# A change to a kernel

A Trainium2 kernel in Tile. Each change is traced through the code before it is run; then its result is given, and at the end why.

## The inputs

From the reference program:

~~~python
kernel_name = 'mk_gnn_resnorm_d4_gnn_r8_89de73'
~~~

The reference program's inputs, by name, type and shape:

~~~text
x: float32 [12500, 64]
src: int32 [200000]
dst: int32 [200000]
edge_type_33: int32 [200000]
edge_weight1: float32 [200000, 1]
L0_gnn_relation_emb: float32 [32, 64]
L1_gnn_msg_W: float32 [2, 64, 129]
L1_gnn_msg_b: float32 [2, 64]
L1_gnn_gru_Wih: float32 [2, 192, 64]
L1_gnn_gru_bih: float32 [2, 192]
L1_gnn_gru_Whh: float32 [2, 192, 64]
L1_gnn_gru_bhh: float32 [2, 192]
L2_gnn_W1_l: float32 [64, 16]
L2_gnn_b1: float32 [16]
L2_gnn_W1_r: float32 [64, 16]
L2_gnn_W2_l: float32 [16, 64]
L2_gnn_b2: float32 [64]
L2_gnn_W2_r: float32 [16, 64]
L3_gnn_W1_l: float32 [128, 64]
L3_gnn_b1: float32 [128]
L3_gnn_W1_r: float32 [128, 64]
L3_gnn_W2_l: float32 [64, 128]
L3_gnn_b2: float32 [64]
L3_gnn_W2_r: float32 [64, 128]
~~~

## The kernel

This version passes the check below. Parts that the changes do not touch are left out, as marked.

~~~python
from contextlib import ExitStack
import numpy as np
import concourse.bass as bass
import concourse.tile as tile
from concourse import mybir
from concourse.bass import ds
from concourse.masks import make_identity
from concourse._compat import with_exitstack
F32 = mybir.dt.float32
BF16 = mybir.dt.bfloat16
I32 = mybir.dt.int32
I16 = mybir.dt.int16
AF = mybir.ActivationFunctionType
OP = mybir.AluOpType
# ... lines 15 to 17 left out
PSUM = bass.MemoryType.PSUM
DRAM = bass.MemoryType.DRAM
P = 128
# ... lines 21 to 24 left out
NP = NB * P
LAST = N - (NB - 1) * P
EP, EJ = 125, 1600
NREL = 33
G = 7
SB = 4 * G
# ... lines 31 to 37 left out
GB = 4
XW = D + 3
HW = D + 4
MIN_NORM = 1e-15
assert EP * EJ == E and VJ * VP == NT and VP <= P and NCH * CH == NB and EJ % SCAT == 0
F16 = mybir.dt.float16
GN = 2 * P
NG = NB // 2
WC = 36
WIN = WC * P
GA = 52
RC = 9
SMP = 8
NPAY = 6
# ... lines 52 to 58 stand in the diff
RW = D + 5
HN = D + 8
assert NB == 2 * NG and NG % HG == 0 and NG % IG == 0 and WC % RC == 0 and GA >= NG and EJ % SMP == 0
@with_exitstack
def general(ctx: ExitStack, tc: tile.TileContext, ins, out: bass.AP):
    nc = tc.nc
    vec, act, pool, pe = nc.vector, nc.scalar, nc.gpsimd, nc.tensor
    tt, ts, stt, copy = vec.tensor_tensor, vec.tensor_scalar, vec.scalar_tensor_tensor, vec.tensor_copy
    const = ctx.enter_context(tc.tile_pool(name="const", bufs=1))
    dram = ctx.enter_context(tc.tile_pool(name="dram", bufs=1, space=DRAM))
# ... lines 69 to 74 left out
    def weights(name, shape):
        t = const.tile(shape, F32, name=f"w_{name}")
        nc.sync.dma_start(out=t, in_=ins[name])
        return t
    rel = const.tile([NREL, D + 2], F32, name="rel")
    nc.sync.dma_start(out=rel[:, 0:D], in_=ins["rel"])
    msg_e = const.tile([P, 2, D], F32, name="msg_e")
    nc.sync.dma_start(out=msg_e, in_=ins["msg_e"].rearrange("t k f -> k t f"))
    msg_n = const.tile([XW, 2, D], F32, name="msg_n")
    nc.sync.dma_start(out=msg_n, in_=ins["msg_n"].rearrange("t k f -> k t f"))
    gru_i = const.tile([D + 1, 2, 3 * D], F32, name="gru_i")
    nc.sync.dma_start(out=gru_i, in_=ins["gru_i"].rearrange("t k f -> k t f"))
    gru_h = const.tile([XW, 2, 3 * D], F32, name="gru_h")
    nc.sync.dma_start(out=gru_h, in_=ins["gru_h"].rearrange("t k f -> k t f"))
    s1_w = weights("s1", [XW, 32])
    s2_w = weights("s2", [33, D])
# ... lines 91 to 94 left out
    nc.sync.dma_start(out=t2_b, in_=ins["t2_b"].to_broadcast([P, D]))
    meta_s = dram.tile([P * NT, 4], F32, name="meta_s")
    meta_d = dram.tile([P * NT, 2], F32, name="meta_d")
    blk_s = dram.tile([1, NT], I32, name="blk_s")
    blk_d = dram.tile([1, NT], I32, name="blk_d")
    with ExitStack() as st:
        sp = st.enter_context(tc.tile_pool(name="sort", bufs=1))
        sw = st.enter_context(tc.tile_pool(name="sort_w", bufs=2))
# ... lines 103 to 105 left out
        before = sp.tile([P, P], F32, name="before")
        pool.affine_select(out=before, in_=ones, compare_op=OP.is_gt, fill=0.0, base=0,
# ... lines 108 to 113 left out
        for k in ("src", "dst", "etype", "eweight"):
            keys[k] = sp.tile([EP, EJ], F32 if k == "eweight" else I32, name=f"k_{k}")
            nc.sync.dma_start(out=keys[k], in_=ins[k])
# ... lines 117 to 125 left out
        for key, other, meta, w, blk in (("src", "dst", meta_s, 4, blk_s), ("dst", "src", meta_d, 2, blk_d)):
            ki = keys[key]
# ... lines 128 to 140 left out
            for b in range(NB):
                junk = sw.tile([EP, EJ], BF16, name="junk")
                ts(junk, kb, float(b), None, OP.is_equal, OP.add, accum_out=cnt[:, b : b + 1])
# ... lines 144 to 156 left out
            tt(base, end, ntf, OP.subtract)
            stt(base, base, float(P), pre, OP.mult, OP.add)
            ts(base, base, 1.0, None, OP.subtract)
            ge = sp.tile([VP, VJ, NB], F32, name="ge")
            tt(ge, tile_no.unsqueeze(2).to_broadcast([VP, VJ, NB]),
               end[:VP].unsqueeze(1).to_broadcast([VP, VJ, NB]), OP.is_ge)
# ... lines 163 to 169 left out
            for b in range(NB):
                m = sw.tile([EP, EJ], I16, name="m")
                ts(m, kb, float(b), None, OP.is_equal)
                run = sw.tile([EP, EJ], F32, name="run")
                vec.tensor_tensor_scan(run, ones_e, m, base[:, b : b + 1], OP.mult, OP.add)
                vec.copy_predicated(slot, m, run)
# ... lines 176 to 181 left out
            stt(pos, lane, float(NT), si, OP.mult, OP.add)
            with tc.For_i(0, EJ, SCAT) as j:
# ... lines 184 to 188 left out
                for c in range(SCAT):
                    s = pool.indirect_dma_start(
                        out=meta[:, :], out_offset=bass.IndirectOffsetOnAxis(ap=pc[:, c : c + 1], axis=0),
# ... lines 192 to 243 left out
    def sum_rows(table, w, meta, mw, blk):
        vec.memset(acc[:, : NB * w], 0.0)
        with ExitStack() as st:
            wp = st.enter_context(tc.tile_pool(name="sum_w", bufs=4))
            pp = st.enter_context(tc.tile_pool(name="sum_p", bufs=4, space=PSUM))
            with tc.For_i(0, NT, TI) as i:
                used.clear()
                mt, bt, ix = load_tiles(wp, meta, mw, blk, i)
                for v0 in range(0, TI, G):
# ... lines 253 to 255 left out
                    oh = wp.tile([P, G, P], F32, name="oh")
# ... lines 257 to 271 left out
        act.activation(v, v, AF.Sqrt, bias=eps, scale=1.0 / D)
# ... lines 273 to 276 left out
    with tc.tile_pool(name="c0", bufs=2) as cp:
# ... lines 278 to 290 left out
    def hyper_nodes():
        table = dram.tile([NP, D + 2], F32, name="tab_h", bufs=2)
        with tc.tile_pool(name="hn", bufs=2) as cp:
# ... lines 294 to 310 left out
    def edge_coefficients(cp, T, HS, RS, dots):
        t_hd, t_tr = dots
        def new(name, pair=False):
            return cp.tile([P, 2, SB] if pair else [P, SB], F32, name=name)
        def both(a):
            return a.unsqueeze(1).to_broadcast([P, 2, SB])
        p2, a = new("p2"), new("a")
        copy(p2, HS[:, :, D + 2])
        copy(a, HS[:, :, D + 3])
        n2, s2 = new("n2", True), new("s2", True)
# ... lines 321 to 324 left out
        q1, f, fi = new("q1"), new("f"), new("fi")
# ... lines 326 to 328 left out
        hd = new("hd", True)
# ... lines 330 to 332 left out
        sc, ni = new("sc", True), new("ni", True)
# ... lines 334 to 336 left out
        y2, xy = new("y2", True), new("xy", True)
# ... lines 338 to 341 left out
        den = new("den", True)
# ... lines 343 to 346 left out
        A, B, D1 = new("A", True), new("B", True), new("D1", True)
# ... lines 348 to 366 left out
        X2 = new("X2", True)
        ts(X2, D1, -1.0, 1.0, OP.mult, OP.add)
        den = new("den1")
# ... lines 370 to 377 left out
        m2 = new("m2")
        tt(m2, c2, D1[:, 1, :], OP.mult)
        ts(m2, m2, -1.0, 1.0, OP.mult, OP.add)
        rt = new("rt", True)
# ... lines 382 to 385 left out
        sq = new("sq", True)
        act.activation(sq, rt, AF.Sqrt)
        vec.reciprocal(sq, sq)
        proj = new("proj")
# ... lines 390 to 394 left out
        uh, ut, ur = new("uh"), new("ut"), new("ur")
# ... lines 396 to 409 left out
        den = new("den1")
# ... lines 411 to 415 left out
        wh = new("wh")
# ... lines 417 to 439 left out
        large = cp.tile([P, SB], I16, name="large")
# ... lines 441 to 453 left out
        lg = new("lg")
# ... lines 455 to 464 left out
    def hyper_hop(table):
        w = D + 2
        vec.memset(acc, 0.0)
        with ExitStack() as st:
            wp = st.enter_context(tc.tile_pool(name="hop_w", bufs=2))
            cp = st.enter_context(tc.tile_pool(name="hop_c", bufs=1))
            pp = st.enter_context(tc.tile_pool(name="hop_p", bufs=1, space=PSUM))
            with tc.For_i(0, NT, TI) as i:
                used.clear()
                mt, bt, ix = load_tiles(wp, meta_s, 4, blk_s, i)
                for s0 in range(0, TI, SB):
                    T = wp.tile([P, SB, D + 2], F32, name="T")
                    HS = wp.tile([P, SB, HW], F32, name="HS")
                    RS = wp.tile([P, SB, D + 2], F32, name="RS")
                    oh = wp.tile([P, SB, P], F32, name="oh")
                    t_hd = wp.tile([P, 2, SB], F32, name="t_hd")
                    t_tr = wp.tile([P, SB], F32, name="t_tr")
                    for g0 in range(0, SB, G):
# ... lines 483 to 498 left out
                        ph = pp.tile([P, G, HW], F32, name="ph")
                        pr = pp.tile([P, G, D + 2], F32, name="pr")
# ... lines 501 to 512 left out
                    wh, wt, wr = edge_coefficients(cp, T, HS, RS, (t_hd, t_tr))
# ... lines 514 to 534 left out
    for hop in range(2):
        hyper_hop(hyper_nodes())
        av = acc_of(D + 2)
        with tc.tile_pool(name="c1", bufs=2) as cp:
# ... lines 539 to 563 left out
    for r in range(2):
# ... lines 565 to 569 left out
        with ExitStack() as st:
            wp = st.enter_context(tc.tile_pool(name="gru_w", bufs=2))
            pp = st.enter_context(tc.tile_pool(name="gru_p", bufs=1, space=PSUM))
            for b0, n in groups():
# ... lines 574 to 589 left out
                at = wp.tile([D + 1, GB, P], F32, name="at")
# ... lines 591 to 608 left out
    with tc.tile_pool(name="c2", bufs=2) as cp:
# ... lines 610 to 613 left out
    with ExitStack() as l2:
# ... lines 615 to 618 left out
        with ExitStack() as st:
            wp = st.enter_context(tc.tile_pool(name="s1_w", bufs=2))
            pp = st.enter_context(tc.tile_pool(name="s1_p", bufs=2, space=PSUM))
# ... lines 622 to 627 left out
                py = pp.tile([P, GB, 32], F32, name="py")
# ... lines 629 to 647 left out
        with ExitStack() as st:
            wp = st.enter_context(tc.tile_pool(name="s2_w", bufs=2))
            pp = st.enter_context(tc.tile_pool(name="s2_p", bufs=2, space=PSUM))
# ... lines 651 to 656 left out
                py = pp.tile([P, GB, D], F32, name="py")
# ... lines 658 to 667 left out
    with ExitStack() as st:
        wp = st.enter_context(tc.tile_pool(name="t_w", bufs=2))
        pp = st.enter_context(tc.tile_pool(name="t_p", bufs=2, space=PSUM))
        for b0, n in groups():
# ... lines 672 to 683 left out
            ph = pp.tile([P, GB, P], F32, name="ph")
# ... lines 685 to 696 left out
    with tc.tile_pool(name="c3", bufs=2) as cp:
# ... lines 698 to 717 left out
def fast(ctx: ExitStack, tc: tile.TileContext, ins, out: bass.AP, flag):
    nc = tc.nc
    vec, act, pool, pe = nc.vector, nc.scalar, nc.gpsimd, nc.tensor
    tt, ts, stt, copy = vec.tensor_tensor, vec.tensor_scalar, vec.scalar_tensor_tensor, vec.tensor_copy
    const = ctx.enter_context(tc.tile_pool(name="const", bufs=1))
    dram = ctx.enter_context(tc.tile_pool(name="dram", bufs=1, space=DRAM))
# ... lines 724 to 729 left out
    iota_p = iota("iota_p", [P, 2], [[P, 2]], mult=1)
# ... lines 731 to 734 left out
    slc = const.tile([P, NG, NG], F16, name="slc")
    d_cols = dram.tile([P, NG, NG], F16, name="d_cols")
    wgt = dram.tile([P, NG, NG], F32, name="wgt")
    hop_rows = dram.tile([NG, NS, 3, HG, P], F16, name="hop_rows")
# ... lines 739 to 742 left out
    with ExitStack() as st:
        sp = st.enter_context(tc.tile_pool(name="sort", bufs=1))
        begin = sp.tile([1, NG], I32, name="begin")
        with ExitStack() as pre:
            sw = pre.enter_context(tc.tile_pool(name="list", bufs=1))
# ... lines 748 to 762 left out
            at = sw.tile([1, NG], F32, name="at")
# ... lines 764 to 783 left out
        wp = st.enter_context(tc.tile_pool(name="bk_w", bufs=2))
        pp = st.enter_context(tc.tile_pool(name="bk_p", bufs=1, space=PSUM))
# ... lines 786 to 796 left out
        later = fixed("later", [WC, WC, P], BF16)
# ... lines 798 to 808 left out
        for b in range(NG):
            at = nc.sync.value_load(begin[0:1, b : b + 1], min_val=0, max_val=EP * EJ - WIN)
# ... lines 811 to 825 left out
            pr = pp.tile([P, WC // RC, 512], F32, name="pr")
# ... lines 827 to 874 left out
            if k == IG - 1:
                bs = slice(b + 1 - IG, b + 1)
                nc.sync.dma_start(out=wgt[:, :, bs], in_=ws)
                for i, r in enumerate((hr[:NG], hr[NG:], yr)):
                    nc.sync.dma_start(out=hop_rows[:, b // IG, i, :, :], in_=r)
# ... lines 880 to 885 left out
        ts(sums[:, 0:1], high, float(P), None, OP.is_gt)
# ... lines 887 to 889 left out
        both = fixed("both", [1, 2], F32)
        copy(both, pf)
        ts(both[:, 1:2], both[:, 1:2], float(EP * EJ), None, OP.not_equal)
        tt(both[:, 0:1], both[:, 0:1], both[:, 1:2], OP.add)
        copy(flag, both[:, 0:1])
    def rows(t):
        return t.rearrange("(b p) w -> p b w", p=P)
    x_in = ins["x"]
# ... lines 898 to 906 left out
    def split(cp, o, x, w):
# ... lines 908 to 910 left out
        tt(r, x, o[:, :, 0:w], OP.subtract)
        act.copy(o[:, :, w : 2 * w], r)
        tt(o[:, :, 2 * w : 3 * w], r, o[:, :, w : 2 * w], OP.subtract)
    def layer_norm(cp, o, y):
# ... lines 915 to 918 left out
        tt(y, y, s.unsqueeze(2).to_broadcast([P, n, D]), OP.subtract)
# ... lines 920 to 923 left out
        act.activation(v, v, AF.Sqrt, bias=eps, scale=1.0 / D)
        vec.reciprocal(v, v)
        tt(o, y, v.unsqueeze(2).to_broadcast([P, n, D]), OP.mult)
# ... lines 927 to 931 left out
    hk = hops.enter_context(tc.tile_pool(name="hop_k", bufs=1))
    HE = slice(3, 3 + D)
    iota_r = hk.tile([P, GN, HG], F16, name="iota_r")
    pool.iota(iota_r, pattern=[[1, GN], [0, HG]], base=0, channel_multiplier=0, allow_small_or_imprecise_dtypes=True)
    relx = hk.tile([P, TW], BF16, name="relx")
    iota_f = hk.tile([P, 1], F32, name="iota_f")
    nident = hk.tile([P, P], BF16, name="nident")
    ts(nident, ident, -1.0, None, OP.mult)
    tabx = hk.tile([P, NB, 3 * TW], BF16, name="tabx")
    with ExitStack() as st:
        cp = st.enter_context(tc.tile_pool(name="c0", bufs=2))
        rel = cp.tile([P, 1, TW], F32, name="rel", bufs=1)
        vec.memset(rel, 0.0)
        nc.sync.dma_start(out=rel[:NREL, 0, 3:], in_=ins["rel"])
# ... lines 946 to 949 left out
        ts(n_rel, rel[:, 0, 1:2], MIN_NORM**2, None, OP.max)
        act.activation(rel[:, 0, 0:1], n_rel, AF.Sqrt)
        vec.reciprocal(rel[:, 0, 2:3], rel[:, 0, 0:1])
        rx = cp.tile([P, 1, 3 * TW], BF16, name="rx", bufs=1)
        split(cp, rx, rel, TW)
        vec.memset(relx, 0.0)
        for i in range(3):
            nc.sync.dma_start(out=relx[i * NREL : (i + 1) * NREL, :], in_=rx[:NREL, 0, i * TW : (i + 1) * TW])
        copy(iota_f, iota_p[:, 0:1])
        for at, by in ((NREL, NREL), (2 * NREL, NREL), (3 * NREL, 1000)):
            n_rel = cp.tile([P, 1], F32, name="n_rel")
            ts(n_rel, iota_p[:, 0:1], float(at), -float(by), OP.is_ge, OP.mult)
            tt(iota_f, iota_f, n_rel, OP.add)
    def hyper_nodes(res):
        table = dram.tile([NP, TW], F32, name="tab_h", bufs=2)
        heads = dram.tile([NP, 3 * RW], BF16, name="heads", bufs=2)
        with tc.tile_pool(name="hn", bufs=2) as cp:
            H = cp.tile([P, NB, HN], F32, name="H", bufs=1)
            for c, cs in chunks():
                t = cp.tile([P, CH, D], F32, name="t")
                if res is None:
                    load_x(t, c)
                    copy(H[:, cs, HE], t)
                else:
                    nc.sync.dma_start(out=t, in_=rows(res)[:, cs, :])
# ... lines 975 to 979 left out
            ts(s, H[:, :, 1], MIN_NORM**2, None, OP.max)
            n = cp.tile([P, NB], F32, name="n", bufs=1)
            act.activation(n, s, AF.Sqrt)
            copy(H[:, :, 0], n)
            act.activation(s, n, AF.Tanh)
            vec.reciprocal(n, n)
            copy(H[:, :, 2], n)
            nc.sync.dma_start(out=rows(table), in_=H[:, :, 0:TW])
# ... lines 988 to 994 left out
            ts(s, s, MIN_NORM, None, OP.max)
            copy(H[:, :, D + 6], s)
            vec.reciprocal(s, s)
            copy(H[:, :, D + 7], s)
            for c, cs in chunks():
                hx = cp.tile([P, CH, 3 * RW], BF16, name="hx")
                split(cp, hx, H[:, cs, 3:], RW)
                split(cp, tabx[:, cs, :], H[:, cs, 0:TW], TW)
                nc.sync.dma_start(out=rows(heads)[:, cs, :], in_=hx)
        return table, heads
    def mean_direction(cp, o, t, cs):
        tt(o, t, dinv[:, cs].unsqueeze(2).to_broadcast([P, CH, D]), OP.mult)
        q = cp.tile([P, CH, D], F32, name="q")
        act.activation(q, o, AF.Square)
        s = cp.tile([P, CH], F32, name="md_s")
        vec.tensor_reduce(s, q, AX.X, OP.add)
        ts(s, s, 1e-24, None, OP.max)
# ... lines 1012 to 1152 stand in the diff
            wp = st.enter_context(tc.tile_pool(name="hop_w", bufs=2))
            cp = st.enter_context(tc.tile_pool(name="hop_c", bufs=1))
            pp = st.enter_context(tc.tile_pool(name="hop_p", bufs=2, space=PSUM))
            st.enter_context(tc.manual_schedule(engines={PE, DVE, mybir.EngineType.Activation, mybir.EngineType.Pool}))
            head, T, HS, RS, cols, coef, wx, mx, ps, gen, pm, oh = ({} for _ in range(12))
            def front(n):
                k, g = divmod(n, NS)
                if g == 0:
                    head[k] = wp.tile([P, 2, 3 * RW], BF16, name="hx")
                    nc.sync.dma_start(out=head[k], in_=rows(heads)[:, 2 * k : 2 * k + 2, :])
                    if extra:
                        wk = wp.tile([P, NG], F32, name="wk")
                        nc.sync.dma_start(out=wk, in_=wgt[:, k, :])
                        wx[k] = wp.tile([P, NG, 4], BF16, name="wx", bufs=4)
                        pool.tensor_copy(wx[k][:, :, 0], wk)
                        pool.tensor_tensor(wk, wk, wx[k][:, :, 0], OP.subtract)
# ... lines 1169 to 1201 stand in the diff
                act.copy(HS[n], ph)
                act.copy(T[n], pt)
                act.copy(RS[n], pr)
            def dots(n):
                k, g = divmod(n, NS)
                s = slice(g * HG, (g + 1) * HG)
                if g == 0:
                    cols[k] = (wp.tile([P, 2, HT, 3], F32, name="nn"), wp.tile([P, HT, 5], F32, name="hc"),
                               wp.tile([P, 2, HT], F32, name="hd"), wp.tile([P, HT], F32, name="t_tr"))
                nn, hc, hd, t_tr = cols[k]
# ... lines 1212 to 1215 left out
                q = wp.tile([P, 3, HG, D], F32, name="q", bufs=1)
# ... lines 1217 to 1219 left out
                for i, o in enumerate((hd[:, 0, s], hd[:, 1, s], t_tr[:, s])):
                    vec.tensor_reduce(o, q[:, i], AX.X, OP.add)
                    yield
            def weigh_tails(n):
                k, g = divmod(n, NS)
                c = coef[k][1][:, g * HG : (g + 1) * HG].unsqueeze(2).to_broadcast([P, HG, D])
                tt(T[n][:, :, 3:], T[n][:, :, 3:], c, OP.mult)
                yield
            def weigh(n, rels):
                k, g = divmod(n, NS)
                x = RS[n][:, :, 3:] if rels else HS[n][:, :, 0:D]
                for t in range(HG):
                    act.mul(x[:, t, :], x[:, t, :], coef[k][2 * rels][:, g * HG + t : g * HG + t + 1])
            def add(n):
                pm[n] = pp.tile([P, HG, D], F32, name="pm")
                for i, x in enumerate((HS[n][:, :, 0:D], RS[n][:, :, 3:], T[n][:, :, 3:])):
                    pe.matmul(pm[n], ident, x, start=i == 0, stop=i == 2, skip_group_check=True)
                del HS[n], T[n], RS[n]
            def part(n, i):
                if i == 0:
                    mx[n] = wp.tile([P, HG, w], BF16, name="mx")
                x = pm[n] if i == 2 else pm[n].bitcast(BF16).rearrange("p g (d h) -> p g d h", h=2)[:, :, :, 1]
                act.activation(mx[n][:, :, i * D : (i + 1) * D], x, AF.Relu)
            def less(n, i):
                pe.matmul(pm[n], nident, mx[n][:, :, i * D : (i + 1) * D], start=False, stop=True, skip_group_check=True)
            def onehots(n):
                k, g = divmod(n, NS)
# ... lines 1247 to 1255 stand in the diff
                    ps[k] = pp.tile([P, 2, w], F32, name="ps", bufs=1)
                for t in range(HG):
                    for q in range(2):
                        pe.matmul(ps[k][:, q, :], oh[n][:, q * P : (q + 1) * P, t], mx[n][:, t, :],
                                  start=g + t + q == 0, stop=g * HG + t == HT - 1, skip_group_check=True)
                del mx[n], pm[n], oh[n]
            def finish(k):
                parts = wp.tile([P, 2, w], F32, name="parts", bufs=1)
# ... lines 1264 to 1269 left out
                ks = slice(2 * k, 2 * k + 2)
                nc.sync.dma_start(out=rows(res)[:, ks, :], in_=t)
                if extra:
                    x = parts[:, :, 3 * D :]
                    pool.tensor_tensor(x[:, :, 1], x[:, :, 1], x[:, :, 2], OP.add)
                    pool.tensor_tensor(wc[:, ks, 0], x[:, :, 0], x[:, :, 1], OP.add)
                    pool.tensor_copy(wc[:, ks, 1], x[:, :, 3])
            def chain(*gens):
# ... lines 1278 to 1298 stand in the diff
            for s in range(n_all + lag_m + 3):
                def has(lag):
                    return 0 <= s - lag < n_all
                fr = front(s) if has(0) else None
                def more():
                    if fr is not None:
                        next(fr, None)
# ... lines 1306 to 1312 stand in the diff
                    bulk.append(onehots(s - lag_m))
                if has(lag_d):
                    bulk.append(dots(s - lag_d))
                if has(lag_m + 2) and (s - lag_m - 2) % NS == NS - 1:
                    bulk.append(finish((s - lag_m - 2) // NS))
                bulk = chain(*bulk)
                k, g = divmod(s - lag_d - NS, NS)
                if 0 <= k < NG and g < len(PLAN):
                    if g == 0:
                        gen[k] = edge_coefficients(cp, *cols[k])
                    for _ in phases(k, *PLAN[g]):
                        next(bulk, None)
                for _ in bulk:
# ... lines 1326 to 1330 left out
                    weigh(s - lag_w, 0)
                if has(lag_m):
                    part(s - lag_m, 1)
                more()
                if has(lag_m):
                    less(s - lag_m, 1)
                if has(lag_w):
# ... lines 1338 to 1343 stand in the diff
                if has(lag_w):
                    add(s - lag_w)
            assert not (gen or pm or mx or HS)
    res = None
# ... lines 1348 to 1354 stand in the diff
    hops.close()
    keep = ctx.enter_context(tc.tile_pool(name="keep", bufs=1))
    def weights(name, shape):
        t = keep.tile(shape, F32, name=f"w_{name}")
        nc.sync.dma_start(out=t, in_=ins[name])
        return t
    msg_e = keep.tile([P, 2, D], F32, name="msg_e")
    nc.sync.dma_start(out=msg_e, in_=ins["msg_e"].rearrange("t k f -> k t f"))
    msg_n = keep.tile([XW, 2, D], F32, name="msg_n")
    nc.sync.dma_start(out=msg_n, in_=ins["msg_n"].rearrange("t k f -> k t f"))
    gru_i = keep.tile([D + 1, 2, 3 * D], F32, name="gru_i")
    nc.sync.dma_start(out=gru_i, in_=ins["gru_i"].rearrange("t k f -> k t f"))
    gru_h = keep.tile([XW, 2, 3 * D], F32, name="gru_h")
    nc.sync.dma_start(out=gru_h, in_=ins["gru_h"].rearrange("t k f -> k t f"))
    s1_w = weights("s1", [XW, 32])
    s2_w = weights("s2", [33, D])
# ... lines 1371 to 1374 left out
    nc.sync.dma_start(out=t2_b, in_=ins["t2_b"].to_broadcast([P, D]))
    X = keep.tile([P, NB, XW], F32, name="X")
    H = keep.tile([P, NB, XW], F32, name="H")
    with tc.tile_pool(name="c1", bufs=2) as cp:
        for c, cs in chunks():
# ... lines 1380 to 1384 left out
            nc.sync.dma_start(out=r, in_=rows(res)[:, cs, :])
            e = cp.tile([P, CH, D], F32, name="e")
            mean_direction(cp, e, r, cs)
            stt(e, e1, 0.5, e, OP.mult, OP.add)
            stt(e, t, 0.25, e, OP.mult, OP.add)
# ... lines 1390 to 1394 left out
    tabs = ctx.enter_context(tc.tile_pool(name="tabs", bufs=1))
    PG = 2 * HG
    iota_r = tabs.tile([P, GN, PG], F16, name="iota_r")
    pool.iota(iota_r, pattern=[[1, GN], [0, PG]], base=0, channel_multiplier=0, allow_small_or_imprecise_dtypes=True)
    dlc = tabs.tile([P, NG, NG], F16, name="dlc")
    nc.sync.dma_start(out=dlc, in_=d_cols)
    acc = tabs.tile([P, NB, D + 1], F32, name="acc")
    xs = tabs.tile([P, NB, 3 * D], BF16, name="xs")
    def table_of(x, w):
        with tc.tile_pool(name="split", bufs=2) as cp:
            for c, cs in chunks():
                split(cp, xs[:, cs, :], x[:, cs, :], w)
    def sum_pass(name, g_rows, s_cols, w, extra=0):
        wx = 3 * w + extra
        nj = min(HG, 512 // wx)
        with ExitStack() as st:
            wp = st.enter_context(tc.tile_pool(name=f"{name}_w", bufs=2))
            pp = st.enter_context(tc.tile_pool(name=f"{name}_p", bufs=2, space=PSUM))
            with tc.For_i(0, NG, IG) as i:
                sc = wp.tile([P, IG, NG], F16, name="sc", bufs=1)
                copy(sc, s_cols[:, ds(i, IG), :])
                parts = wp.tile([P, IG, 2, wx], F32, name="parts", bufs=1)
                pend, jobs = [], []
                def scatter(last=False):
                    while len(pend) > (0 if last else 1):
                        js, gb = pend.pop(0)
# ... lines 1421 to 1426 left out
                def flush():
# ... lines 1428 to 1430 left out
                    pend.append((list(jobs), gb))
                    jobs.clear()
                    scatter()
                for k in range(IG):
                    ps = pp.tile([P, 2, wx], F32, name="ps")
                    for j0 in range(0, NG, PG):
                        n = min(PG, NG - j0)
                        row = wp.tile([P, PG, P], F16, name="row", bufs=4)
                        nc.sync.dma_start(out=row[:, :n, :], in_=g_rows[ds(i + k, 1), j0 : j0 + n, :].rearrange(
                            "o g p -> o (g p)").to_broadcast([P, n * P]))
                        o = wp.tile([P, 2, PG, P], BF16, name="o")
                        for q in range(2):
                            ts(o[:, q, :n, :], row[:, :n, :], iota_p[:, q : q + 1], None, OP.is_equal)
                        s = wp.tile([P, GN, PG], BF16, name="s")
                        tt(s[:, :, :n], iota_r[:, :, :n], sc[:, k, j0 : j0 + n].unsqueeze(1).to_broadcast([P, GN, n]),
                           OP.is_equal)
                        for j in range(j0, j0 + n):
                            if not jobs:
                                pg = pp.tile([P, nj, wx], F32, name="pg", bufs=4)
                            for q in range(2):
                                pe.matmul(pg[:, len(jobs), :], o[:, q, j - j0, :], xs[:, 2 * j + q, 0:wx],
                                          start=q == 0, stop=q == 1)
                            jobs.append((k, j, s, ps))
# ... lines 1454 to 1462 left out
                if extra:
# ... lines 1464 to 1466 left out
    for r in range(2):
        cur = X if r == 0 else H
        table_of(cur[:, :, 0:D], D)
        sum_pass(f"gs{r}", d_rows, slc, D)
        av = acc[:, :NB, 0:D]
        with ExitStack() as st:
            wp = st.enter_context(tc.tile_pool(name="gru_w", bufs=2))
            pp = st.enter_context(tc.tile_pool(name="gru_p", bufs=1, space=PSUM))
            for b0, n in groups():
# ... lines 1476 to 1478 left out
                tt(u[:, :n, D:], cur[:, bs, 0:D], cur[:, bs, D + 1 : D + 2].to_broadcast([P, n, D]), OP.mult)
# ... lines 1480 to 1491 left out
                at = wp.tile([D + 1, GB, P], F32, name="at")
# ... lines 1493 to 1510 left out
    with tc.tile_pool(name="c2", bufs=2) as cp:
# ... lines 1512 to 1515 left out
    with ExitStack() as l2:
# ... lines 1517 to 1519 left out
        with ExitStack() as st:
            wp = st.enter_context(tc.tile_pool(name="s1_w", bufs=2))
            pp = st.enter_context(tc.tile_pool(name="s1_p", bufs=2, space=PSUM))
# ... lines 1523 to 1528 left out
                py = pp.tile([P, GB, 32], F32, name="py")
# ... lines 1530 to 1548 left out
        with ExitStack() as st:
            wp = st.enter_context(tc.tile_pool(name="s2_w", bufs=2))
            pp = st.enter_context(tc.tile_pool(name="s2_p", bufs=2, space=PSUM))
# ... lines 1552 to 1557 left out
                py = pp.tile([P, GB, D], F32, name="py")
# ... lines 1559 to 1566 left out
    with ExitStack() as st:
        wp = st.enter_context(tc.tile_pool(name="t_w", bufs=2))
        pp = st.enter_context(tc.tile_pool(name="t_p", bufs=2, space=PSUM))
        for b0, n in groups():
# ... lines 1571 to 1582 left out
            ph = pp.tile([P, GB, P], F32, name="ph")
# ... lines 1584 to 1595 left out
    with tc.tile_pool(name="c3", bufs=2) as cp:
# ... lines 1597 to 1634 left out
def kernel(**inputs):
# ... lines 1636 to 1638 left out
    arrays, ins = {}, {}
    for name, a in _layout(inputs).items():
        a = np.ascontiguousarray(a)
        arrays[f"in_{name}_dram"] = a
        ins[name] = nc.dram_tensor(f"in_{name}_dram", a.shape, mybir.dt.from_np(a.dtype), kind="ExternalInput").ap()
# ... lines 1644 to 1648 left out
~~~

## The check

Each version is built for the chip and then run in the instruction-level simulator with its race detector on. The run must end, and the outputs must be finite and agree with the reference within bounds. A version can fail by a data race, a semaphore race, a deadlock, NaN or inf, wrong values, a read of memory that it has not written, or a refusal by the build. The simulator fills memory that was never written with NaN and refuses most reads of bytes that still belong to an earlier tile. Tile gives a tile its slot at its first write; tiles of one tag take their slots in the order in which the code first writes them, while other ready work may be reordered; a deadlock over slots is found when the kernel is built. The race detector takes semaphore waits and drains, with what follows from them, as order. Queue order serves between TensorE's matmuls and transposes, except in the row-tile case below; on another engine it does not order a compute instruction's write after an earlier compute instruction's read, whatever the distance. It also counts as data races, when nothing orders them, two engines on one PSUM bank and 32-partition quadrant, reads included; two matmuls from different row tiles of one tiling mode into one bank and quadrant; and two Pool instructions in which different Q7 cores both read or both write the same 16 partitions, the cores being counted from each operand's start partition. A wait on an engine's compute instruction covers its earlier compute instructions. Most reads of SBUF or PSUM bytes last written under another tensor's name are refused, padding included.

## Change 1, to the kernel above

~~~diff
--- before.py
+++ after.py
@@ -52,7 +52,7 @@
 HG = 7
 HT = NG
 NS = HT // HG
-PLAN = ((1, 99), (1, 22), (1, 99), (1, 24), (1, 99), (2, 99))
+PLAN = ((1, 99), (1, 20), (1, 99), (1, 24), (1, 99), (2, 99))
 RING = NS + len(PLAN) + 3
 IG = 7
 TW = D + 3
@@ -1012,141 +1012,174 @@
         act.activation(s, s, AF.Sqrt)
         vec.reciprocal(s, s)
         tt(o, o, s.unsqueeze(2).to_broadcast([P, CH, D]), OP.mult)
+    def in_order(todo):
+        def part(a):
+            return a.tensor.name, a.offset, a.offset + sum((n - 1) * s for s, n in a.ap[1:])
+        def meet(xs, ys):
+            return any(p[0] == q[0] and p[1] <= q[2] and q[1] <= p[2] for p in map(part, xs) for q in map(part, ys))
+        n = len(todo)
+        needs = [[i for i in range(j) if meet(todo[i][2], todo[j][3] + todo[j][2]) or meet(todo[i][3], todo[j][2])]
+                 for j in range(n)]
+        depth = [1] * n
+        for j in reversed(range(n)):
+            for i in needs[j]:
+                depth[i] = max(depth[i], depth[j] + 1)
+        at, res = {}, []
+        while len(res) < n:
+            can = [j for j in range(n) if j not in at and all(i in at for i in needs[j])]
+            late = {j: max((at[i] for i in needs[j]), default=-9) for j in can}
+            j = max(can, key=lambda j: (todo[j][1], min(len(res) - late[j], 3), depth[j], -j))
+            at[j] = len(res)
+            res.append(todo[j][0:2])
+        return res
     def edge_coefficients(cp, nn, hc, hd, t_tr):
+        todo = [[]]
         def new(name, pair=False):
             return cp.tile([P, 2, HT] if pair else [P, HT], F32, name=name)
         def both(a):
             return a.unsqueeze(1).to_broadcast([P, 2, HT])
+        def wait():
+            todo.append([])
+        def later(do, on_act=False):
+            def record(out, *args, **kw):
+                ins = [a for a in args if isinstance(a, bass.AP)]
+                todo[-1].append((lambda: do(out, *args, **kw), on_act, [out], ins))
+            return record
+        tt, ts, stt = later(vec.tensor_tensor), later(vec.tensor_scalar), later(vec.scalar_tensor_tensor)
+        reciprocal, activation = later(vec.reciprocal), later(act.activation, True)
+        copy_predicated = later(vec.copy_predicated)
         n2, s2, ni = nn[:, :, :, 0], nn[:, :, :, 1], nn[:, :, :, 2]
         p2, a, q1, f0, fi = (hc[:, :, k] for k in range(5))
-        w = new("w", True)
-        yield tt(w, n2, both(fi), OP.mult)
+        w = new("w1", True)
+        tt(w, n2, both(fi), OP.mult)
         sc = new("sc", True)
-        act.activation(sc, w, AF.Tanh)
-        yield tt(hd, hd, both(a), OP.mult)
-        yield "wait"
-        yield tt(sc, sc, ni, OP.mult)
+        activation(sc, w, AF.Tanh)
+        tt(hd, hd, both(a), OP.mult)
+        wait()
+        tt(sc, sc, ni, OP.mult)
         y2, xy = new("y2", True), new("xy", True)
-        yield tt(y2, sc, sc, OP.mult)
-        yield tt(y2, y2, s2, OP.mult)
-        yield stt(xy, sc, 2.0, hd, OP.mult, OP.mult)
+        tt(y2, sc, sc, OP.mult)
+        tt(y2, y2, s2, OP.mult)
+        stt(xy, sc, 2.0, hd, OP.mult, OP.mult)
         den = new("den", True)
-        yield tt(den, y2, both(p2), OP.mult)
-        yield stt(den, xy, 1.0, den, OP.add, OP.add)
-        yield ts(den, den, MIN_NORM, None, OP.max)
-        yield vec.reciprocal(den, den)
+        tt(den, y2, both(p2), OP.mult)
+        stt(den, xy, 1.0, den, OP.add, OP.add)
+        ts(den, den, MIN_NORM, None, OP.max)
+        reciprocal(den, den)
         A, B, N1 = new("A", True), new("B", True), new("N1", True)
-        yield stt(A, xy, 1.0, y2, OP.add, OP.add)
-        yield tt(A, A, den, OP.mult)
-        yield tt(den, den, both(q1), OP.mult)
-        yield tt(B, den, sc, OP.mult)
-        yield stt(N1, y2, 1.0, den, OP.subtract, OP.mult)
+        stt(A, xy, 1.0, y2, OP.add, OP.add)
+        tt(A, A, den, OP.mult)
+        tt(den, den, both(q1), OP.mult)
+        tt(B, den, sc, OP.mult)
+        stt(N1, y2, 1.0, den, OP.subtract, OP.mult)
         u, z = new("u"), new("z")
-        w = new("w", True)
-        yield tt(w, hd, B, OP.mult)
-        yield tt(u, A[:, 1, :], p2, OP.mult)
-        yield tt(u, u, w[:, 1, :], OP.add)
-        yield tt(u, u, A[:, 0, :], OP.mult)
-        yield tt(z, A[:, 1, :], w[:, 0, :], OP.mult)
-        yield tt(u, u, z, OP.add)
-        yield tt(z, B[:, 0, :], B[:, 1, :], OP.mult)
-        yield tt(z, z, t_tr, OP.mult)
-        yield tt(u, u, z, OP.add)
-        yield ts(u, u, 2.0, 1.0, OP.mult, OP.add)
+        w = new("w2", True)
+        tt(w, hd, B, OP.mult)
+        tt(u, A[:, 1, :], p2, OP.mult)
+        tt(u, u, w[:, 1, :], OP.add)
+        tt(u, u, A[:, 0, :], OP.mult)
+        tt(z, A[:, 1, :], w[:, 0, :], OP.mult)
+        tt(u, u, z, OP.add)
+        tt(z, B[:, 0, :], B[:, 1, :], OP.mult)
+        tt(z, z, t_tr, OP.mult)
+        tt(u, u, z, OP.add)
+        ts(u, u, 2.0, 1.0, OP.mult, OP.add)
         X2 = new("X2", True)
-        yield ts(X2, N1, 1.0, None, OP.add)
-        den = new("den1")
-        yield tt(den, X2[:, 0, :], X2[:, 1, :], OP.mult)
-        yield tt(den, den, u, OP.add)
-        yield ts(den, den, MIN_NORM, None, OP.max)
-        yield vec.reciprocal(den, den)
+        ts(X2, N1, 1.0, None, OP.add)
+        den = new("dena")
+        tt(den, X2[:, 0, :], X2[:, 1, :], OP.mult)
+        tt(den, den, u, OP.add)
+        ts(den, den, MIN_NORM, None, OP.max)
+        reciprocal(den, den)
         rt = new("rt", True)
-        yield tt(z, N1[:, 0, :], N1[:, 1, :], OP.mult)
-        yield stt(z, z, -1.0, den, OP.mult, OP.mult)
-        yield ts(rt[:, 0, :], z, 1.0, MIN_NORM**2, OP.add, OP.max)
-        yield stt(z, t_tr, 2.0, s2[:, 0, :], OP.mult, OP.add)
-        yield tt(z, z, s2[:, 1, :], OP.add)
-        yield ts(rt[:, 1, :], z, 1e-24, None, OP.max)
+        tt(z, N1[:, 0, :], N1[:, 1, :], OP.mult)
+        stt(z, z, -1.0, den, OP.mult, OP.mult)
+        ts(rt[:, 0, :], z, 1.0, MIN_NORM**2, OP.add, OP.max)
+        stt(z, t_tr, 2.0, s2[:, 0, :], OP.mult, OP.add)
+        tt(z, z, s2[:, 1, :], OP.add)
+        ts(rt[:, 1, :], z, 1e-24, None, OP.max)
         sq = new("sq", True)
-        act.activation(sq, rt, AF.Sqrt)
-        yield tt(u, u, X2[:, 1, :], OP.add)
-        yield "wait"
-        yield vec.reciprocal(sq, sq)
+        activation(sq, rt, AF.Sqrt)
+        tt(u, u, X2[:, 1, :], OP.add)
+        wait()
+        reciprocal(sq, sq)
         proj = new("proj")
-        yield ts(proj, sq[:, 0, :], 1.0 - 0.004, 1.0, OP.mult, OP.min)
-        yield tt(den, den, proj, OP.mult)
+        ts(proj, sq[:, 0, :], 1.0 - 0.004, 1.0, OP.mult, OP.min)
+        tt(den, den, proj, OP.mult)
         cc = new("cc", True)
-        yield tt(cc[:, 0, :], u, den, OP.mult)
-        yield tt(cc[:, 1, :], N1[:, 0, :], den, OP.mult)
-        yield tt(A, A, cc, OP.mult)
+        tt(cc[:, 0, :], u, den, OP.mult)
+        tt(cc[:, 1, :], N1[:, 0, :], den, OP.mult)
+        tt(A, A, cc, OP.mult)
         uh = new("uh")
-        yield tt(uh, A[:, 0, :], A[:, 1, :], OP.subtract)
+        tt(uh, A[:, 0, :], A[:, 1, :], OP.subtract)
         U = new("U", True)
-        yield tt(U, B, cc, OP.mult)
-        yield tt(proj, proj, proj, OP.mult)
+        tt(U, B, cc, OP.mult)
+        tt(proj, proj, proj, OP.mult)
         m2 = new("m2")
-        yield tt(m2, rt[:, 0, :], proj, OP.mult)
+        tt(m2, rt[:, 0, :], proj, OP.mult)
         e = new("e")
-        w = new("w", True)
-        yield tt(w, U, hd, OP.mult)
-        yield tt(e, uh, p2, OP.mult)
-        yield tt(e, e, w[:, 0, :], OP.add)
-        yield tt(e, e, w[:, 1, :], OP.subtract)
-        yield ts(e, e, -2.0, 1.0, OP.mult, OP.add)
-        den = new("den1")
-        yield tt(den, p2, m2, OP.mult)
-        yield tt(den, den, e, OP.add)
-        yield ts(den, den, MIN_NORM, None, OP.max)
-        yield vec.reciprocal(den, den)
-        yield tt(e, e, m2, OP.add)
+        w = new("w3", True)
+        tt(w, U, hd, OP.mult)
+        tt(e, uh, p2, OP.mult)
+        tt(e, e, w[:, 0, :], OP.add)
+        tt(e, e, w[:, 1, :], OP.subtract)
+        ts(e, e, -2.0, 1.0, OP.mult, OP.add)
+        den = new("denb")
+        tt(den, p2, m2, OP.mult)
+        tt(den, den, e, OP.add)
+        ts(den, den, MIN_NORM, None, OP.max)
+        reciprocal(den, den)
+        tt(e, e, m2, OP.add)
         wh = cp.tile([P, HT], F32, name="wh", bufs=2)
-        yield tt(wh, q1, uh, OP.mult)
-        yield tt(wh, wh, e, OP.subtract)
-        w = new("w", True)
-        yield tt(w, U, both(q1), OP.mult)
-        yield tt(hd, hd, w, OP.mult)
-        yield tt(e, hd[:, 0, :], hd[:, 1, :], OP.subtract)
-        yield tt(z, wh, p2, OP.mult)
-        yield stt(z, e, 2.0, z, OP.mult, OP.add)
-        yield tt(z, z, wh, OP.mult)
-        yield tt(y2, w, w, OP.mult)
-        yield tt(y2, y2, s2, OP.mult)
-        yield tt(z, z, y2[:, 0, :], OP.add)
-        yield tt(e, w[:, 0, :], w[:, 1, :], OP.mult)
-        yield tt(e, e, t_tr, OP.mult)
-        yield stt(e, e, -2.0, y2[:, 1, :], OP.mult, OP.add)
-        yield tt(z, z, e, OP.add)
-        yield tt(z, z, den, OP.mult)
-        yield tt(z, z, den, OP.mult)
+        tt(wh, q1, uh, OP.mult)
+        tt(wh, wh, e, OP.subtract)
+        w = new("w4", True)
+        tt(w, U, both(q1), OP.mult)
+        tt(hd, hd, w, OP.mult)
+        tt(e, hd[:, 0, :], hd[:, 1, :], OP.subtract)
+        tt(z, wh, p2, OP.mult)
+        stt(z, e, 2.0, z, OP.mult, OP.add)
+        tt(z, z, wh, OP.mult)
+        tt(y2, w, w, OP.mult)
+        tt(y2, y2, s2, OP.mult)
+        tt(z, z, y2[:, 0, :], OP.add)
+        tt(e, w[:, 0, :], w[:, 1, :], OP.mult)
+        tt(e, e, t_tr, OP.mult)
+        stt(e, e, -2.0, y2[:, 1, :], OP.mult, OP.add)
+        tt(z, z, e, OP.add)
+        tt(z, z, den, OP.mult)
+        tt(z, z, den, OP.mult)
         f = new("f")
-        yield tt(e, den, q1, OP.mult)
-        yield stt(e, m2, 1.0, e, OP.subtract, OP.mult)
+        tt(e, den, q1, OP.mult)
+        stt(e, m2, 1.0, e, OP.subtract, OP.mult)
         large = cp.tile([P, HT], I16, name="large")
-        yield ts(large, e, 1.0, 0.25, OP.add, OP.is_gt)
-        yield ts(e, e, 1.0, None, OP.add)
-        yield vec.copy_predicated(z, large, e)
-        yield ts(z, z, MIN_NORM**2, None, OP.max)
+        ts(large, e, 1.0, 0.25, OP.add, OP.is_gt)
+        ts(e, e, 1.0, None, OP.add)
+        copy_predicated(z, large, e)
+        ts(z, z, MIN_NORM**2, None, OP.max)
         n = new("n")
-        act.activation(n, z, AF.Sqrt)
-        yield tt(f, f0, den, OP.mult)
-        yield tt(wh, wh, a, OP.mult)
-        yield "wait"
-        yield vec.reciprocal(z, n)
-        yield tt(f, f, z, OP.mult)
+        activation(n, z, AF.Sqrt)
+        tt(f, f0, den, OP.mult)
+        tt(wh, wh, a, OP.mult)
+        wait()
+        reciprocal(z, n)
+        tt(f, f, z, OP.mult)
         lg = new("lg", True)
-        yield ts(n, n, 1.0 - 1e-7, None, OP.min)
-        act.activation(lg[:, 0, :], n, AF.Ln, bias=1.0)
-        act.activation(lg[:, 1, :], n, AF.Ln, bias=1.0, scale=-1.0)
-        yield "wait"
-        yield tt(z, lg[:, 0, :], lg[:, 1, :], OP.subtract)
-        yield stt(f, z, 0.5, f, OP.mult, OP.mult)
-        yield tt(wh, wh, f, OP.mult)
-        yield tt(w, w, both(f), OP.mult)
+        ts(n, n, 1.0 - 1e-7, None, OP.min)
+        activation(lg[:, 0, :], n, AF.Ln, bias=1.0)
+        activation(lg[:, 1, :], n, AF.Ln, bias=1.0, scale=-1.0)
+        wait()
+        tt(z, lg[:, 0, :], lg[:, 1, :], OP.subtract)
+        stt(f, z, 0.5, f, OP.mult, OP.mult)
+        tt(wh, wh, f, OP.mult)
+        tt(w, w, both(f), OP.mult)
         wtr = cp.tile([P, 2, HT], F32, name="wtr", bufs=2)
-        yield stt(wtr[:, 0, :], sq[:, 1, :], 1e-7, w[:, 0, :], OP.mult, OP.add)
-        yield stt(wtr[:, 1, :], sq[:, 1, :], 1e-7, w[:, 1, :], OP.mult, OP.subtract)
-        return wh, wtr[:, 0, :], wtr[:, 1, :]
-    def hyper_hop(heads, extra, res):
+        stt(wtr[:, 0, :], sq[:, 1, :], 1e-7, w[:, 0, :], OP.mult, OP.add)
+        stt(wtr[:, 1, :], sq[:, 1, :], 1e-7, w[:, 1, :], OP.mult, OP.subtract)
+        return [in_order(p) for p in todo], (wh, wtr[:, 0, :], wtr[:, 1, :])
+    by_node = [dram.tile([NG * NS // 2 + 1, P, 5, HG, P], BF16, name=f"by_node{i}") for i in range(2)]
+    by_edge = dram.tile([NG * NS, P, GN, HG], BF16, name="by_edge")
+    def hyper_hop(heads, extra, res, first):
         w = 3 * D + extra
         n_all = NG * NS
         with ExitStack() as st:
@@ -1169,33 +1202,35 @@
                         pool.tensor_copy(wx[k][:, :, 1], wk)
                         pool.tensor_tensor(wx[k][:, :, 2], wk, wx[k][:, :, 1], OP.subtract)
                         pool.memset(wx[k][:, :, 3], 1.0)
-                row = wp.tile([P, 3, HG, P], F16, name="row")
-                nc.sync.dma_start(out=row, in_=hop_rows[k : k + 1, g].rearrange("a f b p -> a (f b p)").to_broadcast(
-                    [P, 3 * HG * P]))
-                o0 = wp.tile([P, 2, HG, P], BF16, name="o0")
-                ts(o0, row[:, 0:2], iota_p[:, 0:1], None, OP.is_equal)
-                o1 = wp.tile([P, 2, HG, P], BF16, name="o1")
-                ts(o1, row[:, 0:2], iota_p[:, 1:2], None, OP.is_equal)
-                o2 = wp.tile([P, HG, P], BF16, name="o2")
-                ts(o2, row[:, 2], iota_f, None, OP.is_equal)
+                o = wp.tile([P, 5, HG, P], BF16, name="o", bufs=2 if first else 3)
+                if first:
+                    row = wp.tile([P, 3, HG, P], F16, name="row")
+                    nc.sync.dma_start(out=row, in_=hop_rows[k : k + 1, g].rearrange(
+                        "a f b p -> a (f b p)").to_broadcast([P, 3 * HG * P]))
+                    ts(o[:, 0:2], row[:, 0:2], iota_p[:, 0:1], None, OP.is_equal)
+                    ts(o[:, 2:4], row[:, 0:2], iota_p[:, 1:2], None, OP.is_equal)
+                    ts(o[:, 4], row[:, 2], iota_f, None, OP.is_equal)
+                    nc.sync.dma_start(out=by_node[n % 2][n // 2], in_=o)
+                else:
+                    nc.sync.dma_start(out=o, in_=by_node[n % 2][n // 2])
                 ph = pp.tile([P, HG, RW], F32, name="ph")
                 pt = pp.tile([P, HG, TW], F32, name="pt")
                 pr = pp.tile([P, HG, TW], F32, name="pr", bufs=1)
                 yield
                 for t in range(HG):
-                    for q, o in ((0, o0), (1, o1)):
+                    for q in range(2):
                         for i in range(3):
-                            pe.matmul(ph[:, t, :], o[:, 0, t, :], head[k][:, q, i * RW : (i + 1) * RW],
+                            pe.matmul(ph[:, t, :], o[:, 2 * q, t, :], head[k][:, q, i * RW : (i + 1) * RW],
                                       start=q + i == 0, stop=q + i == 3)
                 yield
                 for t in range(HG):
-                    for q, o in ((0, o0), (1, o1)):
+                    for q in range(2):
                         for i in range(3):
-                            pe.matmul(pt[:, t, :], o[:, 1, t, :], tabx[:, 2 * (g * HG + t) + q, i * TW : (i + 1) * TW],
+                            pe.matmul(pt[:, t, :], o[:, 2 * q + 1, t, :], tabx[:, 2 * (g * HG + t) + q, i * TW : (i + 1) * TW],
                                       start=q + i == 0, stop=q + i == 3)
                 yield
                 for t in range(HG):
-                    pe.matmul(pr[:, t, :], o2[:, t, :], relx, start=True, stop=True)
+                    pe.matmul(pr[:, t, :], o[:, 4, t, :], relx, start=True, stop=True)
                 HS[n] = wp.tile([P, HG, RW], F32, name="HS", bufs=RING)
                 T[n] = wp.tile([P, HG, TW], F32, name="T", bufs=RING)
                 RS[n] = wp.tile([P, HG, TW], F32, name="RS", bufs=RING)
@@ -1247,9 +1282,13 @@
                 s = slice(g * HG, (g + 1) * HG)
                 if extra:
                     pool.tensor_copy(mx[n][:, :, 3 * D :], wx[k][:, s, :])
-                oh[n] = wp.tile([P, GN, HG], BF16, name="oh")
-                tt(oh[n], iota_r, slc[:, k, s].unsqueeze(1).to_broadcast([P, GN, HG]), OP.is_equal)
-                yield
+                oh[n] = wp.tile([P, GN, HG], BF16, name="oh", bufs=2 if first else 3)
+                if first:
+                    tt(oh[n], iota_r, slc[:, k, s].unsqueeze(1).to_broadcast([P, GN, HG]), OP.is_equal)
+                    yield
+                    nc.sync.dma_start(out=by_edge[n], in_=oh[n])
+                else:
+                    nc.sync.dma_start(out=oh[n], in_=by_edge[n])
             def scatter(n):
                 k, g = divmod(n, NS)
                 if g == 0:
@@ -1278,21 +1317,25 @@
                 for g in gens:
                     yield from g
             def phases(k, waits, limit):
+                todo, c = gen[k]
                 n = 0
-                while k in gen and n < limit:
-                    try:
-                        r = next(gen[k])
-                    except StopIteration as e:
-                        coef[k] = e.value
-                        del gen[k]
-                        return
-                    if r == "wait":
+                while todo and n < limit:
+                    if not todo[0]:
+                        todo.pop(0)
                         waits -= 1
                         if waits == 0:
-                            return
+                            break
+                        continue
+                    do, on_act = todo[0].pop(0)
+                    if on_act:
+                        behind.append(do)
                     else:
+                        do()
                         n += 1
                         yield
+                if not todo:
+                    coef[k] = c
+                    del gen[k]
             lag_d = 2
             lag_w = lag_d + NS + len(PLAN)
             lag_m = lag_w + 2
@@ -1306,7 +1349,7 @@
                 more()
                 if has(lag_m):
                     part(s - lag_m, 0)
-                bulk = []
+                bulk, behind = [], []
                 if has(lag_w):
                     bulk.append(weigh_tails(s - lag_w))
                 if has(lag_m):
@@ -1338,6 +1381,8 @@
                     weigh(s - lag_w, 1)
                 if has(lag_m):
                     part(s - lag_m, 2)
+                for do in behind:
+                    do()
                 more()
                 if has(lag_m + 1):
                     scatter(s - lag_m - 1)
@@ -1348,7 +1393,7 @@
     for hop in range(2):
         table, heads = hyper_nodes(res)
         res = dram.tile([NP, D], F32, name="res", bufs=2)
-        hyper_hop(heads, 0 if hop else 4, res)
+        hyper_hop(heads, 0 if hop else 4, res, hop == 0)
         if hop == 0:
             ts(dinv, wc[:, :, 1], 1.0, None, OP.max)
             vec.reciprocal(dinv, dinv)
~~~

### Trace

1. The hunks, in order.
 - PLAN: the second entry goes from (1, 22) to (1, 20). The last entry, (2, 99), is unchanged.
 - `in_order` is new. It sorts one list of recorded instructions by operand overlap, with ScalarE entries first.
 - `edge_coefficients` no longer yields. It records closures into `todo` lists split by `wait()`. Tags `w` and `den1` become `w1`..`w4`, `dena`, `denb`.
 - `by_node` and `by_edge` are new DRAM tiles. `hyper_hop` takes `first`.
 - `front`: `o0`, `o1`, `o2` merge into `o` [P, 5, HG, P]. It is computed and stored in the first hop and loaded in the second.
 - `onehots`: `oh` is stored in the first hop and loaded in the second.
 - `phases`: walks the lists. ScalarE entries go to `behind`.
 - Step loop: `behind` is created per step and run after `part(s - lag_m, 2)`.
 - The call passes `hop == 0`.

2. Are the numbers consistent? HG = 7 and NG % HG == 0 with HT = NG, so NS = NG // 7. With GA = 52 ≥ NG, NG is at most 49 and NS at most 7. `by_node[n % 2][n // 2]` has NG*NS // 2 + 1 entries per tile. The last n is NG*NS − 1, so n // 2 stays below that length, and `by_edge[n]` ends at NG*NS − 1. Indices hold.

3. Do the matmul planes match the old ones? `ts(o[:, 0:2], ..., iota_p[:, 0:1])` gives plane 0 heads and plane 1 tails for q = 0. `o[:, 2:4]` gives the same for q = 1, and `o[:, 4]` the relation. `o[:, 2 * q, t, :]` reads 0 and 2, `o[:, 2 * q + 1, t, :]` reads 1 and 3, and `o[:, 4, t, :]` reads the relation. These equal the old operands, and PSUM targets and start flags are unchanged.

4. Can the second hop read DRAM the first did not write? The first hop runs `front(n)` and `onehots(n)` for every n below n_all, each with one store of the full tile. The second hop's loads name the same tiles and indices. Tile tracks the write-to-read dependency on a pool tile and generates the semaphores, so queue order is not needed. The store of `o` also reads a slot that must be released before reuse, which Tile tracks as well.

5. Space. An `o` slot is 5·7·128·2 = 8960 bytes, the sum of the three old tiles. The second hop drops two `row` slots of 5376 bytes and adds one `o` and one `oh` (256·7·2 = 3584), a net 1792 bytes. It also lacks `wx` and `wk`. The `w` and `den` tags add about 1.4 KiB at HT = 49. The total cannot be formed, since pool lines are left out, so nothing is concluded.

6. Does `in_order` keep dependencies? For i < j it records a need when i's output meets j's inputs or output, or i's inputs meet j's output. That is RAW, WAW and WAR, with ranges bounded conservatively from offset and steps. `copy_predicated(z, large, e)` has z as output, so its dependence on the old z is covered as WAW. Strided views of `hc` and `nn` overlap only pessimistically. Within a list the returned order is sound, provided each entry is really issued at its place.

7. Are entries issued at their place? `phases` calls `do()` for DVE entries at once but does `behind.append(do)` for ScalarE ones. Those run later in the same step, at `for do in behind: do()`, after the whole `for _ in phases(k, *PLAN[g])` loop. So every ScalarE entry moves behind all DVE entries of its step. The question is whether one of those DVE entries needs it.
 - List 0: tanh writes `sc` from `w1`. The rest is `tt(hd, ...)`, which is independent. Entry 0 is (1, 99): the list empties, `todo.pop(0)`, waits 0, break. `sc` is read only from the next step.
 - List 1 has 35 DVE entries: 20 under (1, 20), 15 under (1, 99), then the break. Sqrt writes `sq` from `rt`, and no remaining entry in list 1 writes `rt` or reads `sq`. If the priority puts it earlier, that still holds.
 - List 2 has 45: 24, then 21, then the break. Sqrt writes `n` from `z`. The only entries that can follow are `f` and `wh` products, which touch neither.

8. The last plan entry is (2, 99), covering lists 3 and 4. For k = 0, at g = 5: list 3 issues `reciprocal(z, n)`, `tt(f, f, z)` and `ts(n, n, ...)`. Its two Ln entries, writing `lg[:, 0, :]` and `lg[:, 1, :]`, are only appended to `behind`. Then `if not todo[0]` pops the list and waits goes from 2 to 1. The test `if waits == 0` fails and `continue` goes on into list 4 in the same step.

9. List 4's only first candidate is `tt(z, lg[:, 0, :], lg[:, 1, :], OP.subtract)`, since `f` needs the new `z` and the rest chains on `f`. It is executed by `do()` at once. Is anything in between that flushes `behind`? The loop body is only `next(bulk, None)`, and the flush stands after `part(s - lag_m, 2)`. So the subtraction is traced before either Ln.

10. What is in `lg` then? `lg = new("lg", True)` makes a fresh tile for each k, and its only writers are the two deferred Ln entries. Tile derives dependencies from trace order, so it sees a read with no earlier write, and then two ScalarE writes that must follow that read. No RAW wait to the Ln can arise. The old code called `act.activation(lg...)` inline before yielding "wait", so (2, 99) was harmless there. For k = 0 the bytes were never written as `lg`; for later k any slot content belongs to an earlier tile.

11. Remaining places. The second-hop `onehots` still contains a `yield` in its other branch, so it stays a generator and `bulk.append` is valid. The emptied last list pops and `coef[k] = c` is set in the same step, before `weigh` needs it. `in_order` uses `isinstance(a, bass.AP)`; whether tiles satisfy it is not printed, and the finding does not depend on it.

12. Weighing. The finding of steps 8 to 10 holds for every k and every schedule: a DVE read of `lg` before any write of that tile. It should be met as a read of unwritten memory, in the simulator. NaN reaching the result, or a builder refusal under another name, is the less likely form. Space is an unformed lesser risk. The forecast is a failure by reading memory never written.

Verdict before the run: it reads memory that it has not written, or goes out of bounds (chance of passing: 4 in 100).

### Result

The version read memory that it had not written, or went out of bounds.

~~~text
RuntimeError: Attempt to read data for sbuf tensor lg_13552 (id: 891) accessed memory that's uninitialized
~~~

## Trying a fix

Steps 8 to 10 found it: `lg_13552` is the `lg` that list 4's subtraction reads while both Ln entries still sit in `behind`. A repair must issue them before `continue` enters list 4; flushing there needs no longer PLAN, hence no larger `RING` or lags.

~~~diff
--- before.py
+++ after.py
@@ -1326,4 +1326,7 @@
                         if waits == 0:
                             break
+                        for do in behind:
+                            do()
+                        behind.clear()
                         continue
                     do, on_act = todo[0].pop(0)
~~~

Both Ln writes are now traced after the `ts` on `n` and before the subtraction, so Tile orders the read after them; `clear` prevents a second issue at the step's end. Only the (2, 99) entry takes this path, and the old kernel also issued Ln inline there. No tile or buffer is added. The remaining risk is a fault the early stop hid, above all in the second hop's DRAM loads; step 4 supports those, so passing is likely. Chance of passing: 87 in 100.

The patched version passed the check.

The run confirms that the order is cured. It does not test the second hop's loads apart from the rest, and the patched version was not run on a chip. Given up is one deferral: at this list boundary the two Ln entries no longer wait until after `part(s - lag_m, 2)`; the other ScalarE entries still do. The printed lines show no other place to mend, since each of the other PLAN entries either breaks at its list's end or, as `(1, 20)` and `(1, 24)` do, stops at its limit inside a list.

## Why change 1 failed

The deciding rule is how Tile works: dependencies follow the order in which instructions are traced, so a read gets no wait on a write that is traced later. Before the change `act.activation(lg...)` was called inline before `yield "wait"`, which kept `(2, 99)` safe. A chip would be harmed too (not run): the program itself reads the bytes before computing them, so the coefficients come from leftover contents.

The trace in hindsight. Steps 7 to 10 decided it, and they hold: step 7 found the deferral, step 8 the list boundary crossed with waits at 1, steps 9 and 10 the read ahead of its only writers. The recounts agree: 35 VectorE entries in list 1 (20 and 15), 45 in list 2 (24 and 21), and a net 1792 bytes in step 5. Step 5 could not form the total without the left-out pool lines and drew no conclusion; the patched version has the same tiles, so its pass settles space and the `isinstance(a, bass.AP)` doubt of step 11, as well as the DRAM reuse of step 4 for the checker.

To carry over. When a change queues one engine's instructions for later issue while another's go out at once, check that each queued instruction is issued before the first instruction that reads what it writes, or that overwrites what it reads or writes. A wait boundary that is crossed within one step, as here, is one place where this can break.
